# A change to a kernel

A Trainium2 kernel in raw Bass. Each change is traced through the code before it is run; then its result is given, and at the end why.

## The inputs

From the reference program:

~~~python
kernel_name = 'mk_hybrid_d1_jaxref_r8_1bf10c'
~~~

The reference program's inputs, by name, type and shape:

~~~text
L0_attn_a_x: float32 [4, 1024, 128]
L0_attn_a_W_kv: float32 [128, 32]
L0_attn_a_g_kv: float32 [32]
L0_attn_a_W_kdec: float32 [32, 128]
L0_attn_a_W_vdec: float32 [32, 128]
L0_attn_a_W_q: float32 [128, 64]
L0_attn_a_W_qdec: float32 [64, 128]
L0_attn_a_W_krope: float32 [128, 512]
L0_attn_a_W_qrope: float32 [64, 512]
L0_attn_a_W_o: float32 [128, 128]
L0_attn_b_time_decay: float32 [128]
L0_attn_b_time_first: float32 [128]
L0_attn_b_time_mix: float32 [128]
L0_attn_b_Wk: float32 [128, 128]
L0_attn_b_Wv: float32 [128, 128]
L0_attn_b_Wr: float32 [128, 128]
L0_attn_b_Wo: float32 [128, 128]
L0_ffn_W1: float32 [512, 128]
L0_ffn_b1: float32 [512]
L0_ffn_W2: float32 [128, 512]
L0_ffn_b2: float32 [128]
~~~

## The kernel

This version passes the check below. Parts that the changes do not touch are left out, as marked.

~~~python
import numpy as np
import concourse.bass as bass
from concourse import mybir
from contextlib import ExitStack
F32 = mybir.dt.float32
F32R = mybir.dt.float32r
BF16 = mybir.dt.bfloat16
ALU = mybir.AluOpType
ACT = mybir.ActivationFunctionType
AX = mybir.AxisListType
P = 128
B, T, C = 4, 1024, 128
NB = T // P
H = 512
NHEAD, HD, ROPE = 16, 8, 32
QR, KVR = 64, 32
G, HG = 4, 4
SCALE = float(1.0 / np.sqrt(np.float32(HD + ROPE)))
RMS_EPS, LN_EPS = 1e-6, 1e-5
NEVER = -3.0e38
NTERM = 3 * (HD + ROPE)
MROW = NTERM
VW = 32
ARING = 3
PRING = 8
STEPS = [(1, j) for j in range(NB)] + [(0, j) for j in range(NB // 2)]
NSTEP = len(STEPS)
PIECES = ([(h, i, 1) for h in range(HG) for i in range(NB // 2, NB)]
          + [(h, i, 0) for h in range(HG) for i in range(NB)])
NEED_FIRST_HALF = HG * NB // 2
NPIECE = len(PIECES)
SHARE = [8, 5, 5, 5, 5, 4, 3, 3, 4, 4, 2, 0]
LAST_SHARE = max(t for t in range(NSTEP) if SHARE[t])
assert sum(SHARE) == NPIECE and NPIECE % ARING == 0
UNITS = [("q", 1), ("k", 1), ("q", 0), ("k", 0)]
UNIT_STEP = {1: 0, 2: 1, 3: 2, 4: 3}
NDMA = 12
FF = 4 * C
NF = FF // P
NCH = 4
CHUNKS = B * T // H
PER_BATCH = T // H
NUNIT = 3 * CHUNKS
K_CLAMP, K_EPS = 60.0, 1e-16
BY_ACT = 1
NFIRST, NCONST, NLOAD = 6, 6, 10 + NF
SETUP = 4
TURN_AT = (6, 8)
def pieces_at(t):
    start = sum(SHARE[:t])
    return list(range(start, start + SHARE[t]))
def misc_uses(g, last):
    at = {t: [] for t in range(NSTEP)}
    rope_on = not (last and g >= 2)
    if rope_on:
        for t, u in UNIT_STEP.items():
            at[t].append(("rope", u))
# ... lines 58 to 77 left out
    def __init__(self, keys, start, per, b):
        self.at = {}
        n = list(start)
        for use, key in enumerate(keys):
            bank = use % 2
            n[bank] += 1
            self.at[key] = (bank, b * per[bank] + n[bank])
        self.end = tuple(n)
    def __call__(self, *key):
        return self.at[key]
def build_program(nc, x, W_kv, g_kv, W_kdec, W_vdec, W_q, W_qdec, W_krope, W_qrope, W_o, time_decay, time_first, time_mix,
                  Wk, Wv, Wr, Wo, W1, b1, W2, b2, tables, out):
    with ExitStack() as ctx:
        def sb(name, shape, dt=F32):
            return ctx.enter_context(nc.sbuf_tensor(name, shape, dt))
        def sem(name):
            return ctx.enter_context(nc.semaphore(name))
        def view(base, at, *shape):
            size = int(np.prod(shape))
            flat = base[:] if len(base.shape) == 2 else base[:].rearrange("p a b -> p (a b)" if len(base.shape) == 3
                                                                          else "p a b c -> p (a b c)")
            part = flat[:, at:at + size]
            if len(shape) == 1:
                return part
            if len(shape) == 2:
                return part.rearrange("p (a b) -> p a b", a=shape[0])
            return part.rearrange("p (a b c) -> p a b c", a=shape[0], b=shape[1])
# ... lines 105 to 139 left out
        xs = sb("xs", [P, B * NB, C])
# ... lines 141 to 165 left out
        b1_col = sb("b1_col", [P, NF])
        b2_col = sb("b2_col", [P, 1])
        cols_in = sb("cols_in", [P, 3])
        rate = sb("rate", [P, 1])
        decay = sb("decay", [P, 1])
        first_w = sb("first_w", [P, 1])
        unmix = sb("unmix", [P, 1])
        eps_col = sb("eps_col", [P, 1])
        st = sb("st", [P, 2, NCH, 6])
        mv2 = sb("mv2", [P, 2, NCH, 2])
        ve = sb("ve", [P, 2, NCH])
        rs = sb("rs", [P, 2, NCH])
        xh = view(swp, 0, 2, NCH, C)
        xT_hi = view(cont_hi, 0, 2, H)
        xT_lo = view(cont_lo, 0, 2, H)
        hid = view(probs, 0, NF, H)
        hid_hi = view(qs[0], 0, 2, NF, H)
        hid_lo = view(ks[0], 0, 2, NF, H)
        yT = view(oT, 0, H)
        xw = view(v_now, 0, 2, 1 + H)
        sk = view(v_now, 2 * (1 + H), 2, 1 + H)
        skv = view(v_now, 4 * (1 + H), 2, 1 + H)
        kmin, ek, sig, kv = (view(probs, (NF + n) * H, H) for n in range(4))
        wkv0, wkv = (view(xT, n * H, H) for n in range(2))
        wk0, wk = (view(v_next, n * H, H) for n in range(2))
        rec, mixed = (view(swp, (2 + n) * H, H) for n in range(2))
        def bank(name):
            return ctx.enter_context(nc.psum_tensor(name, [P, H], F32))
# ... lines 194 to 231 left out
        loads = sem("loads")
        ones_ready = sem("ones_ready")
        edge_ready = sem("edge_ready")
        abs_sum = sem("abs_sum")
        abs_total = sem("abs_total")
        tern = sem("tern")
        turned = sem("turned")
        w_ready = sem("w_ready")
        col_step = sem("col_step")
        unmix_ready = sem("unmix_ready")
        stat_step = sem("stat_step")
        rs_ready = sem("rs_ready")
        xh_ready = sem("xh_ready")
        t_full = sem("t_full")
        t_read = sem("t_read")
        lo_ready = sem("lo_ready")
        u_full = sem("u_full")
        gelu_done = sem("gelu_done")
        hi_ready = sem("hi_ready")
        act_hi = sem("act_hi")
        hid_split = sem("hid_split")
        last_split = sem("last_split")
        y_full = sem("y_full")
        y_read = sem("y_read")
        z_full = sem("z_full")
# ... lines 257 to 272 left out
        def lin(b, per, c):
            return b * per + c
        def after(b, g, per, k):
            return b * (G * per) + (g * per + k + 1)
        def nxt(b, g, by):
            return (b + 1, g + by - G) if g + by >= G else (b, g + by)
        def first(b, g=0):
            return isinstance(b, int) and b == 0 and g == 0
# ... lines 281 to 285 left out
        def body_keys(last):
            keys = [(*k, g) for g in range(G) for ks_ in misc_uses(g, last).values() for k in ks_]
            return keys + [("turn_end", 0, 0), ("hT", 0, 0), ("hT", 1, 0), ("wo", 0, 0), ("wo", 1, 0)]
        n_body = len(body_keys(False))
        def body_count(b, last):
            return Count(body_keys(last), prologue.end, ((n_body + 1) // 2, n_body // 2), b)
        def split(eng, b, g, u):
            n = after(b, g, 4, u)
            if isinstance(b, int) and n <= 4:
                eng.wait_ge(first_split, n)
            else:
                eng.wait_ge(rope_split, n - 4)
        def full(eng, use):
            eng.wait_ge(misc_full[use[0]], use[1])
            return misc[use[0]]
        def read(eng, use):
            eng.wait_ge(misc_read[use[0]], use[1])
        finals = body_count(B - 1, True)
        def high_ready(eng, n, f):
            if f < NF - BY_ACT:
                eng.wait_ge(hi_ready, (NF - BY_ACT) * n + f + 1)
            else:
                eng.wait_ge(act_hi, BY_ACT * n + f - (NF - BY_ACT) + 1)
        def split_done(eng, n, f):
            if f < NF - 1:
                eng.wait_ge(hid_split, (NF - 1) * n + f + 1)
            else:
                eng.wait_ge(last_split, n + 1)
        def phase(u):
            return u // CHUNKS
        def is_ff(u):
            return 0 <= u < NUNIT and phase(u) != 1
        def is_rwkv(u):
            return 0 <= u < NUNIT and phase(u) == 1
        def ff_before(u):
            return min(u, CHUNKS) + max(u - 2 * CHUNKS, 0)
        def rw_before(u):
            return min(max(u - CHUNKS, 0), CHUNKS)
        def banks_before(u):
            return NF * ff_before(u) + 3 * rw_before(u)
# ... lines 326 to 328 left out
            def take(use):
                bank, n = use
                if not (isinstance(n, int) and n == 1):
                    pe.wait_ge(misc_read[bank], n - 1)
                return misc[bank]
            def give(ins, use):
                ins.then_inc(misc_full[use[0]], 1)
# ... lines 336 to 364 left out
            def rope_unit(gg, u, use):
                name, k = UNITS[u]
                ps = take(use)
                w, src = (w_qrope, qT) if name == "q" else (w_krope, xT)
                give(nc.tensor.matmul(ps[:, :], w[:, gg, :], src[:, k * H:(k + 1) * H], start=True, stop=True), use)
# ... lines 370 to 384 left out
            def turn_max(b, g, use):
                ps = take(use)
                pe.wait_ge(max_joined, after(b, g, 1, 0))
                give(nc.tensor.transpose(ps[0:HG * NB, 0:P], mx[:, 0, :, :].rearrange("p h i -> p (h i)"), ident[:]), use)
# ... lines 389 to 419 left out
            def turn_half(b, g, c, use):
                ps = take(use)
                pe.wait_ge(acc_out, lin(b, 2 * G, 2 * g + 2 - c))
                for i in range(4):
                    ins = nc.tensor.transpose(ps[:, i * P:(i + 1) * P], oT[:, c, i * P:(i + 1) * P], ident[:])
                give(ins, use)
# ... lines 426 to 469 left out
            def body(b, last):
                count = body_count(b, last)
                for g in range(G):
                    stage(b, g, last, count)
                values(b, G - 1, NSTEP - 1)
                if last:
                    pe.wait_ge(w_ready, 4)
                    turn_rows(1)
                turn_half(b, G - 1, 0, count("turn_end", 0, 0))
                if last:
                    pe.wait_ge(w_ready, 5)
                    hidden(0)
                for k in range(2):
                    use = count("hT", k, 0)
                    ps = take(use)
                    read(pe, count("turn_end", 0, 0))
                    for i in range(4):
                        ins = nc.tensor.transpose(ps[:, i * P:(i + 1) * P], heads[:, 4 * k + i, :], ident[:])
                    give(ins, use)
                for k in range(2):
                    use = count("wo", k, 0)
                    ps = take(use)
                    read(pe, count("hT", k, 0))
                    for i in range(4):
                        at = (4 * k + i) * P
                        ins = nc.tensor.matmul(ps[:, i * P:(i + 1) * P], headsT[:, at:at + P], w_o[:],
                                               start=True, stop=True)
                    give(ins, use)
            def turn_rows(u):
                pe.wait_ge(xh_ready, u + 1)
                if u >= 2:
                    pe.wait_ge(t_read, u - 1)
                    if is_ff(u - 2):
                        pe.wait_ge(lo_ready, ff_before(u - 2) + 1)
                for i in range(NCH):
                    ins = nc.tensor.transpose(t_ps[u % 2][:, i * P:(i + 1) * P], xh[:, u % 2, i, :], ident[:])
                ins.then_inc(t_full, 1)
            def free_bank(u, f):
                if u > 0 and is_ff(u - 1):
                    pe.wait_ge(gelu_done, NF * ff_before(u - 1) + f + 1)
                elif is_rwkv(u - 1) and f < 3:
                    if f == 0:
                        pe.wait_ge(kmin_done, rw_before(u - 1) + 1)
                    elif f == 1:
                        pe.wait_ge(kv_done, rw_before(u - 1) + 1)
                    else:
                        pe.wait_ge(sig_done, rw_before(u - 1) + 1)
            def hidden(u):
                pe.wait_ge(lo_ready, ff_before(u) + 1)
                for f in range(NF):
                    free_bank(u, f)
                    nc.tensor.matmul(u_ps[f][:, :], w1T[:, f, :], xT_hi[:, u % 2, :], start=True, stop=False)
                    nc.tensor.matmul(u_ps[f][:, :], w1T[:, f, :], xT_lo[:, u % 2, :], start=False, stop=True).then_inc(u_full, 1)
            def outputs(u):
                n = ff_before(u)
                split_done(pe, n, NF - 2)
                split_done(pe, n, NF - 1)
                if n > 0:
                    pe.wait_ge(y_read, n)
                for f in range(NF):
                    nc.tensor.matmul(y_ps[:, :], w2T[:, f, :], hid_hi[:, u % 2, f, :], start=(f == 0), stop=False)
                    ins = nc.tensor.matmul(y_ps[:, :], w2T[:, f, :], hid_lo[:, u % 2, f, :], start=False, stop=(f == NF - 1))
                ins.then_inc(y_full, 1)
            def turn_outputs(u):
                pe.wait_ge(y_read, ff_before(u) + 1)
                if u > 0:
                    pe.wait_ge(added, u)
                for i in range(NCH):
                    ins = nc.tensor.transpose(z_ps[:, i * P:(i + 1) * P], yT[:, i * P:(i + 1) * P], ident[:])
                ins.then_inc(z_full, 1)
            def kvr(u):
                n = rw_before(u)
                pe.wait_ge(t_read, u + 1)
                if n % PER_BATCH:
                    pe.wait_ge(edge_moved, n // PER_BATCH + 1)
                for f in range(3):
                    free_bank(u, f)
                    nc.tensor.matmul(u_ps[f][:, :], w_own[:, f, :], xw[:, u % 2, 1:1 + H], start=True, stop=False)
                    nc.tensor.matmul(u_ps[f][:, :], w_former[:, f, :], xw[:, u % 2, 0:H], start=False, stop=True).then_inc(u_full, 1)
            def project(u):
                pe.wait_ge(pool_step, 3 * (rw_before(u) + 1))
                pe.wait_ge(added, u)
                for i in range(NCH):
                    ins = nc.tensor.matmul(z_ps[:, i * P:(i + 1) * P], mixed[:, i * P:(i + 1) * P], wrT[:, 3, :],
                                           start=True, stop=True)
                ins.then_inc(z_full, 1)
            def setup(t):
                if t == 1:
                    pe.wait_ge(ones_ready, 2)
                    for m in range(2):
                        pe.wait_ge(abs_sum, m + 1)
                        nc.tensor.matmul(a_ps[0][:, m:m + 1], ones[:], wsum[:, m:m + 1], start=True, stop=True).then_inc(abs_total, 1)
                if t == 3:
                    pe.wait_ge(loads, 16 * NLOAD)
                    for f in range(NF):
                        ins = nc.tensor.transpose(a_ps[1][:, f * P:(f + 1) * P], wr_raw[:, f, :], ident[:])
                    ins.then_inc(turned, 1)
                for m, w, to in ((0, w1, a_ps[2]), (1, w2, a_ps[0])):
                    if t == TURN_AT[m]:
                        pe.wait_ge(tern, 8 * (m + 1))
                        for f in range(NF):
                            ins = nc.tensor.transpose(to[:, f * P:(f + 1) * P], w[:, f, :], ident[:])
                        ins.then_inc(turned, 1)
                if t == NSTEP - 1:
                    pe.wait_ge(w_ready, 1)
                    turn_rows(0)
# ... lines 576 to 615 left out
        def _(act):
            def prep(bn, name, k, use):
# ... lines 618 to 631 left out
                elif name == "kvT":
                    nc.scalar.activation(kvT[:, cols], ps[0:KVR, :], ACT.Copy, scale=g_col[:, 0:1]).then_inc(free, 1)
                elif name == "v":
                    nc.scalar.activation(v_next[:, 4 * k:4 * k + 4, :].rearrange("p i c -> p (i c)"), ps[:, :],
# ... lines 636 to 639 left out
            def rope_rows(b, g, u, use):
                name, k = UNITS[u]
                x_ = 0 if name == "q" else 1
                cols = slice(k * H, (k + 1) * H)
                ps = full(act, use)
                if not first(b, g):
                    split(act, b, g, u - 4)
                nc.scalar.activation(raw[:, x_, cols], ps[:, :], ACT.Copy).then_inc(misc_read[use[0]], 1)
            def exponential(b, g, t, h):
                c, j = STEPS[t]
                n = 4 * t + h
                lo = max(c * H, j * P) - c * H
                act.wait_ge(b_full, after(b, g, 4 * NSTEP, n))
                if h == 0 and not (g == 0 and t < 2):
                    act.wait_ge(pv_done, after(b, g, NSTEP, t - 2))
                nc.scalar.activation(probs[:, n % PRING, lo:H], b_ps[n % 2][:, lo:H], ACT.Exp,
                                     scale=SCALE).then_inc(probs_ready, 1)
            def copies(b, g, t, last, count):
                br, gr = nxt(b, g, 2)
                for name, k in misc_uses(g, last)[t]:
                    if name == "rope":
                        rope_rows(br, gr, k, count(name, k, g))
                    else:
                        prep(b + 1, name, k, count(name, k, g))
            def body(b, last):
                count = body_count(b, last)
                for g in range(G):
                    for t in range(NSTEP):
                        for h in range(HG):
                            exponential(b, g, t, h)
                        copies(b, g, t, last, count)
                        if last and g == G - 1 and t == 0:
                            act.wait_ge(loads, 16 * NLOAD)
                            nc.scalar.activation(rate[:], cols_in[:, 0:1], ACT.Exp).then_inc(col_step, 1)
                            act.wait_ge(col_step, 1)
                            nc.scalar.activation(decay[:], rate[:], ACT.Exp, scale=-1.0).then_inc(col_step, 1)
                            nc.scalar.activation(first_w[:], cols_in[:, 1:2], ACT.Exp).then_inc(col_step, 1)
                if last:
                    for k in range(2):
                        act.wait_ge(half_in[k], 16 * NDMA * G * B)
                    take_rows(0)
                for k in range(2):
                    use = count("hT", k, 0)
                    ps = full(act, use)
                    nc.scalar.activation(headsT[:, k * H:(k + 1) * H], ps[:, :], ACT.Copy).then_inc(misc_read[use[0]], 1)
            def take_rows(u):
                act.wait_ge(t_full, u + 1)
                if is_ff(u):
                    if u >= 2 and is_ff(u - 2):
                        act.wait_ge(u_full, banks_before(u - 1))
                    nc.scalar.activation(xT_hi[:, u % 2, :], t_ps[u % 2][:, :], ACT.Copy).then_inc(t_read, 1)
                else:
                    n = rw_before(u)
                    if n >= 2:
                        act.wait_ge(u_full, banks_before(u - 1))
                        if n % PER_BATCH == 0:
                            act.wait_ge(edge_moved, n // PER_BATCH)
                    nc.scalar.activation(xw[:, u % 2, 1:1 + H], t_ps[u % 2][:, :], ACT.Copy).then_inc(t_read, 1)
                    if n % PER_BATCH:
                        act.wait_ge(t_read, u)
                        nc.scalar.activation(xw[:, u % 2, 0:1], xw[:, 1 - u % 2, H:1 + H], ACT.Copy).then_inc(edge_moved, 1)
            def gelus(u):
                n = ff_before(u)
                for f in range(NF):
                    act.wait_ge(u_full, banks_before(u) + f + 1)
                    if n > 0:
                        split_done(act, n - 1, f)
                    if f >= NF - BY_ACT:
                        if n >= 2:
                            act.wait_ge(y_full, n - 1)
                        nc.scalar.activation(hid_hi[:, u % 2, f, :], u_ps[f][:, :], ACT.Gelu, bias=b1_col[:, f:f + 1]).then_inc(act_hi, 1)
                    nc.scalar.activation(hid[:, f, :], u_ps[f][:, :], ACT.Gelu, bias=b1_col[:, f:f + 1]).then_inc(gelu_done, 1)
            def out_rows_(u):
                n = ff_before(u)
                act.wait_ge(y_full, n + 1)
                if n > 0:
                    act.wait_ge(z_full, u)
                nc.scalar.activation(yT[:, :], y_ps[:, :], ACT.Identity, bias=b2_col[:, 0:1]).then_inc(y_read, 1)
            def rwkv_maps(u):
                n = rw_before(u)
                act.wait_ge(kmin_done, n + 1)
                if n > 0:
                    act.wait_ge(kv_done, n)
                    act.wait_ge(scanned, 2 * n)
                    act.wait_ge(wk_now, n)
                nc.scalar.activation(ek[:, :], kmin[:, :], ACT.Exp).then_inc(exp_done, 1)
                act.wait_ge(exp_done, n + 1)
                if n > 0:
                    act.wait_ge(wk_ready, n)
                nc.scalar.activation(wk0[:, :], ek[:, :], ACT.Identity, bias=eps_col[:, 0:1], scale=first_w[:, 0:1]).then_inc(wk_now, 1)
                act.wait_ge(kv_done, n + 1)
                if n > 0:
                    act.wait_ge(pool_step, 3 * n - 2)
                nc.scalar.activation(wkv0[:, :], kv[:, :], ACT.Copy, scale=first_w[:, 0:1]).then_inc(wkv_now, 1)
                act.wait_ge(u_full, banks_before(u) + 3)
                if n > 0:
                    act.wait_ge(pool_step, 3 * n)
                nc.scalar.activation(sig[:, :], u_ps[2][:, :], ACT.Sigmoid).then_inc(sig_done, 1)
# ... lines 738 to 759 left out
            act.wait_ge(weights_ordered, 4 * G)
            for b in range(B - 1):
                body(b, False)
            body(B - 1, True)
            act.wait_ge(col_step, 3)
            act.wait_ge(ones_ready, 2)
            act.wait_ge(pv_done, NSTEP * G * B)
            for u in range(NUNIT + 1):
                if u + 1 < NUNIT:
                    take_rows(u + 1)
                if u == 7:
                    act.wait_ge(edge_ready, 3)
                if is_ff(u):
                    gelus(u)
                elif is_rwkv(u):
                    rwkv_maps(u)
                if is_ff(u - 1):
                    out_rows_(u - 1)
        @block.vector
        def _(dve):
            def ln_stats(bn):
                dve.wait_ge(x_in[bn], 16)
                for i in range(NB):
                    ins = nc.vector.bn_stats(stats[:, i, :], xs[:, bn * NB + i, :])
                ins.then_inc(ln_step, 1)
                dve.wait_ge(ln_step, lin(bn, 4, 1))
                for i in range(NB):
                    ins = nc.vector.bn_aggr(mv[:, i, :], stats[:, i, :])
                ins.then_inc(ln_step, 1)
                dve.wait_ge(ln_step, lin(bn, 4, 2))
                nc.vector.tensor_scalar(var_eps[:], mv[:, :, 1], LN_EPS, None, ALU.add).then_inc(ln_step, 1)
            def ln_apply(bn):
                dve.wait_ge(rstd_ready, lin(bn, 2, 1))
                for i in range(NB):
                    ins = nc.vector.tensor_scalar(xn[:, i, :], xs[:, bn * NB + i, :], mv[:, i, 0:1], rstd[:, i:i + 1],
                                                  ALU.subtract, ALU.mult)
                ins.then_inc(ln_step, 1)
            def kv_squares(bn, use):
                ps = full(dve, use)
                nc.vector.tensor_copy(kvn[:].rearrange("p i r -> p (i r)"), ps[:, 0:NB * KVR]).then_inc(misc_read[use[0]], 1)
                read(dve, use)
                nc.vector.tensor_tensor(kvsq[:], kvn[:], kvn[:], ALU.mult).then_inc(kv_step, 1)
                dve.wait_ge(kv_step, lin(bn, 4, 1))
                nc.vector.tensor_reduce(kvss[:], kvsq[:], AX.X, ALU.add).then_inc(kv_step, 1)
                dve.wait_ge(kv_step, lin(bn, 4, 2))
                nc.vector.tensor_scalar(kvms[:], kvss[:], 1.0 / KVR, RMS_EPS, ALU.mult, ALU.add).then_inc(kv_step, 1)
            def kv_apply(bn):
                dve.wait_ge(rstd_ready, lin(bn, 2, 2))
                for i in range(NB):
                    ins = nc.vector.tensor_scalar(kvn[:, i, :], kvn[:, i, :], kvr[:, i:i + 1], None, ALU.mult)
                ins.then_inc(kv_step, 1)
            def content_low(bn, name, k, use):
                x_ = 0 if name == "qc" else 1
                cols = slice(k * H, (k + 1) * H)
                dve.wait_ge(cont_rounded, lin(bn, 4, 2 * x_ + k + 1))
                ps = misc[use[0]]
                nc.vector.tensor_tensor(cont_lo[:, x_, cols], ps[:, :], cont_hi[:, x_, cols].bitcast(F32),
                                        ALU.subtract).then_inc(misc_read[use[0]], 1)
            def set_v(bn, use):
                read(dve, use)
                nc.vector.tensor_copy(v_now[:, :, :, 0:HD], v_next[:].rearrange("p i (h d) -> p i h d", d=HD)).then_inc(v_set, 1)
# ... lines 821 to 834 left out
            def join_max(b, g):
                dve.wait_ge(max_done, after(b, g, NPIECE, NPIECE - 1))
                half = NB // 2
                nc.vector.tensor_tensor(mx[:, 0, :, half:NB], mx[:, 0, :, half:NB], mx[:, 1, :, half:NB],
                                        ALU.max).then_inc(max_joined, 1)
            def split_max(b, g, use):
                ps = full(dve, use)
                if not first(b, g):
                    dve.wait_ge(m_in, after(b, g, 32, -1))
                nc.vector.tensor_copy(m_hi, ps[0:HG * NB, 0:P]).then_inc(max_rounded, 1)
                dve.wait_ge(max_rounded, after(b, g, 1, 0))
                nc.vector.tensor_tensor(m_lo, ps[0:HG * NB, 0:P], m_hi.bitcast(F32),
                                        ALU.subtract).then_inc(misc_read[use[0]], 1)
            def copy_acc(b, g, c):
                dve.wait_ge(pv_done, after(b, g, NSTEP, NB - 1 if c == 1 else NSTEP - 1))
                nc.vector.tensor_copy(oT[:, c, :], acc[:, :]).then_inc(acc_out, 1)
            def normalise(b, g, c, use):
                ps = full(dve, use)[:, :].rearrange("p (i h v) -> p i h v", i=4, v=VW)
                nc.vector.reciprocal(rsum[:, c, :, :], ps[:, :, :, HD]).then_inc(rsum_ready, 1)
                dve.wait_ge(rsum_ready, lin(b, 2 * G, 2 * g + 2 - c))
                w = HG * HD
                dst = heads[:, 4 * c:4 * c + 4, g * w:(g + 1) * w].rearrange("p i (h d) -> p i h d", d=HD)
                nc.vector.tensor_tensor(dst, ps[:, :, :, 0:HD],
                                        rsum[:, c, :, :].unsqueeze(3).broadcast_to([P, 4, HG, HD]),
                                        ALU.mult).then_inc(misc_read[use[0]], 1)
            def stats_of(u):
                n = u % CHUNKS
                if phase(u) == 0:
                    read(dve, body_count(n // PER_BATCH, n // PER_BATCH == B - 1)("wo", n % PER_BATCH, 0))
                else:
                    dve.wait_ge(added, u - CHUNKS + 1)
                for i in range(NCH):
                    ins = nc.vector.bn_stats(st[:, u % 2, i, :], xs[:, n * NCH + i, :])
                ins.then_inc(stat_step, 1)
                dve.wait_ge(stat_step, 3 * u + 1)
                for i in range(NCH):
                    ins = nc.vector.bn_aggr(mv2[:, u % 2, i, :], st[:, u % 2, i, :])
                ins.then_inc(stat_step, 1)
                dve.wait_ge(stat_step, 3 * u + 2)
                nc.vector.tensor_scalar(ve[:, u % 2, :], mv2[:, u % 2, :, 1], LN_EPS, None, ALU.add).then_inc(stat_step, 1)
            def apply(u):
                n = u % CHUNKS
                dve.wait_ge(rs_ready, u + 1)
                if u >= 2:
                    dve.wait_ge(t_full, u - 1)
                for i in range(NCH):
                    ins = nc.vector.tensor_scalar(xh[:, u % 2, i, :], xs[:, n * NCH + i, :], mv2[:, u % 2, i, 0:1],
                                                  rs[:, u % 2, i:i + 1], ALU.subtract, ALU.mult)
                ins.then_inc(xh_ready, 1)
            def low_rows(u):
                dve.wait_ge(t_read, u + 1)
                if u >= 2 and is_ff(u - 2):
                    dve.wait_ge(u_full, banks_before(u - 1))
                nc.vector.tensor_tensor(xT_lo[:, u % 2, :], t_ps[u % 2][:, :], xT_hi[:, u % 2, :].bitcast(F32),
                                        ALU.subtract).then_inc(lo_ready, 1)
            def hidden_high(u):
                n = ff_before(u)
                for f in range(NF - BY_ACT):
                    dve.wait_ge(gelu_done, NF * n + f + 1)
                    if n >= 2:
                        dve.wait_ge(y_full, n - 1)
                    nc.vector.tensor_copy(hid_hi[:, u % 2, f, :], hid[:, f, :]).then_inc(hi_ready, 1)
            def hidden_last_low(u):
                n = ff_before(u)
                f = NF - 1
                dve.wait_ge(gelu_done, NF * n + f + 1)
                if n >= 2:
                    dve.wait_ge(y_full, n - 1)
                nc.vector.tensor_tensor(hid_lo[:, u % 2, f, :], hid[:, f, :], hid_hi[:, u % 2, f, :].bitcast(F32),
                                        ALU.subtract).then_inc(last_split, 1)
            def add(u):
                n = u % CHUNKS
                dve.wait_ge(z_full, u + 1)
                rows = xs[:, n * NCH:(n + 1) * NCH, :].rearrange("p i c -> p (i c)")
                nc.vector.tensor_tensor(rows, z_ps[:, :], rows, ALU.add).then_inc(added, 1)
            def clamp(u):
                n = rw_before(u)
                dve.wait_ge(u_full, banks_before(u) + 1)
                if n > 0:
                    dve.wait_ge(exp_done, n)
                nc.vector.tensor_scalar(kmin[:, :], u_ps[0][:, :], K_CLAMP, None, ALU.min).then_inc(kmin_done, 1)
            def rwkv_sums(u):
                n = rw_before(u)
# ... lines 918 to 927 left out
                if n > 0:
                    dve.wait_ge(wkv_now, n)
                    dve.wait_ge(scanned, 2 * n)
                nc.vector.tensor_tensor(kv[:, :], u_ps[1][:, :], ek[:, :], ALU.mult).then_inc(kv_done, 1)
                rate_ = decay[:, 0:1].broadcast_to([P, H])
                if n >= 2:
                    dve.wait_ge(wk_ready, n - 1)
                    dve.wait_ge(pool_step, 3 * n - 5)
                nc.vector.tensor_tensor_scan(sk[:, p_, 1:1 + H], rate_, ek[:, :], start[0], ALU.mult, ALU.add).then_inc(scanned, 1)
                dve.wait_ge(kv_done, n + 1)
                nc.vector.tensor_tensor_scan(skv[:, p_, 1:1 + H], rate_, kv[:, :], start[1], ALU.mult, ALU.add).then_inc(scanned, 1)
            def rwkv_ratio(u):
                n = rw_before(u)
                dve.wait_ge(wk_ready, n + 1)
                if n > 0:
                    dve.wait_ge(pool_step, 3 * n - 1)
                nc.vector.reciprocal(rec[:, :], wk[:, :]).then_inc(rec_ready, 1)
# ... lines 945 to 947 left out
                def step(k, ins):
                    ins.then_inc(tern, 1)
                    dve.wait_ge(tern, 8 * m + k)
# ... lines 951 to 958 left out
            def setup(t):
                if t == 0:
                    dve.wait_ge(loads, 16 * NLOAD)
                    for m, w in enumerate((w1, w2)):
                        nc.vector.tensor_reduce(wsum[:, m:m + 1], w[:], AX.XY, ALU.add, apply_absolute_value=True).then_inc(abs_sum, 1)
                    nc.vector.tensor_scalar(unmix[:], cols_in[:, 2:3], -1.0, 1.0, ALU.mult, ALU.add).then_inc(unmix_ready, 1)
                if t == 2:
                    ternary(0, w1)
                if t == 4:
                    ternary(1, w2)
                    dve.wait_ge(turned, 1)
                    nc.vector.tensor_copy(wrT[:].rearrange("p a c -> p (a c)"), a_ps[1][:, :]).then_inc(w_ready, 1)
                    dve.wait_ge(w_ready, 1)
                    dve.wait_ge(unmix_ready, 1)
                    nc.vector.tensor_scalar(w_own[:], wrT[:, 0:3, :], cols_in[:, 2:3], None, ALU.mult).then_inc(w_ready, 1)
                    nc.vector.tensor_scalar(w_former[:], wrT[:, 0:3, :], unmix[:, 0:1], None, ALU.mult).then_inc(w_ready, 1)
                    for k in range(2):
                        dve.wait_ge(half_in[k], 16 * NDMA * G * B)
                for m, w, bank_ in ((0, w1T, a_ps[2]), (1, w2T, a_ps[0])):
                    if t == TURN_AT[m]:
                        dve.wait_ge(turned, 2 + m)
                        nc.vector.tensor_copy(w[:].rearrange("p a c -> p (a c)"), bank_[:, :]).then_inc(w_ready, 1)
                if t == 8:
                    stats_of(0)
                if t == 9:
                    apply(0)
                    stats_of(1)
            def body(b, last):
                count = body_count(b, last)
                for g in range(G):
                    more = not (last and g == G - 1)
                    ba, ga = nxt(b, g, 1)
                    br, gr = nxt(b, g, 2)
                    for t in range(NSTEP):
                        if t == LAST_SHARE + 1 and more:
                            join_max(ba, ga)
                        if t == 1 and g > 0:
                            copy_acc(b, g - 1, 0)
                        if t == 3 and g > 0:
                            normalise(b, g - 1, 0, count("turn", 0, g))
                        if t == 9:
                            copy_acc(b, g, 1)
                        if t == 11:
                            normalise(b, g, 1, count("turn", 1, g))
                        if not last and (g, t) == (0, 3):
                            ln_stats(b + 1)
                        if not last and (g, t) == (1, 0):
                            ln_apply(b + 1)
                        if not last and (g, t) == (1, 8):
                            kv_squares(b + 1, count("kv", 0, 1))
                        if not last and (g, t) == (1, 9):
                            kv_apply(b + 1)
                        if not last and g == 2 and t in (6, 7):
                            for k in range(2):
                                name = "qc" if t == 6 else "kc"
                                content_low(b + 1, name, k, count(name, k, 2))
                        if more:
                            for n in pieces_at(t):
                                maximum(ba, ga, n)
                        if last and g == G - 1:
                            setup(t)
                    if more:
                        split_max(ba, ga, count("max", 0, g))
                if last:
                    apply(1)
                copy_acc(b, G - 1, 0)
                if last:
                    low_rows(0)
                normalise(b, G - 1, 0, count("turn_end", 0, 0))
                if not last:
                    set_v(b + 1, count("v", 1, 2))
                for k in range(2):
                    use = count("wo", k, 0)
                    ps = full(dve, use)
                    at = b * NB + 4 * k
                    rows = xs[:, at:at + 4, :].rearrange("p i c -> p (i c)")
                    nc.vector.tensor_tensor(rows, ps[:, :], rows, ALU.add).then_inc(misc_read[use[0]], 1)
            def rope_first(u, use):
# ... lines 1037 to 1043 left out
                for to, at in ((0, P // 2), (P // 2, 0)):
                    nc.vector.tensor_tensor(swp[to:to + P // 2, x_, cols], raw[at:at + P // 2, x_, cols],
                                            sin[at:at + P // 2, cols], ALU.mult).then_inc(first_mul, 1)
                dve.wait_ge(first_mul, 5 * u + 2)
                nc.vector.tensor_tensor(r, r, cos[:, cols], ALU.mult).then_inc(first_mul, 1)
                dve.wait_ge(first_mul, 5 * u + 3)
                nc.vector.tensor_tensor(r, r, s, ALU.add).then_inc(first_mul, 1)
# ... lines 1051 to 1053 left out
                nc.vector.tensor_tensor(rope_lo[:, x_, cols], r, rope_hi[:, x_, cols].bitcast(F32),
                                        ALU.subtract).then_inc(first_split, 1)
            nc.vector.memset(heads[0:2, :, :], -1.0).then_inc(setup_done, 1)
            nc.vector.memset(future_strip[:, 0:H - P], 0.0).then_inc(setup_done, 1)
# ... lines 1058 to 1080 left out
                body(b, False)
            body(B - 1, True)
            dve.wait_ge(pv_done, NSTEP * G * B)
            for t_ in (xw, sk, skv):
                nc.vector.memset(t_[:, 0, 0:1], 0.0).then_inc(edge_ready, 1)
            dve.wait_ge(col_step, 3)
            stats_of(2)
            for u in range(NUNIT + 2):
                if is_ff(u + 1):
                    low_rows(u + 1)
                if is_rwkv(u):
                    clamp(u)
                if u + 2 < NUNIT:
                    apply(u + 2)
                if u + 3 < NUNIT:
                    stats_of(u + 3)
                if is_ff(u):
                    hidden_high(u)
                elif is_rwkv(u):
                    rwkv_sums(u)
                if u > 1:
                    add(u - 2)
                if is_ff(u):
                    hidden_last_low(u)
                elif is_rwkv(u):
                    rwkv_ratio(u)
        @block.gpsimd
        def _(pool):
            def power(bn, which):
                if which == 0:
                    pool.wait_ge(ln_step, lin(bn, 4, 3))
                    nc.gpsimd.tensor_tensor(rstd[:], var_eps[:], half_neg[:], ALU.pow).then_inc(rstd_ready, 1)
                else:
                    pool.wait_ge(kv_step, lin(bn, 4, 3))
                    nc.gpsimd.tensor_tensor(kvr[:], kvms[:], half_neg[:], ALU.pow).then_inc(rstd_ready, 1)
                pool.wait_ge(rstd_ready, lin(bn, 2, which + 1))
            def rope(b, g, u, use):
                name, k = UNITS[u]
                x_ = 0 if name == "q" else 1
                cols = slice(k * H, (k + 1) * H)
                r, s = raw[:, x_, cols], swp[:, x_, cols]
                read(pool, use)
                if not ((b, g) == (0, 1) and u == 0):
                    split(pool, b, g, u - 1)
                for n, (to, at) in enumerate(((0, P // 2), (P // 2, 0))):
                    if n == 1:
                        pool.wait_ge(rope_mul, after(b, g, 16, 4 * u - 16))
                    nc.gpsimd.tensor_tensor(swp[to:to + P // 2, x_, cols], raw[at:at + P // 2, x_, cols],
                                            sin[at:at + P // 2, cols], ALU.mult).then_inc(rope_mul, 1)
                pool.wait_ge(rope_mul, after(b, g, 16, 4 * u - 15))
                nc.gpsimd.tensor_tensor(r, r, cos[:, cols], ALU.mult).then_inc(rope_mul, 1)
                pool.wait_ge(rope_mul, after(b, g, 16, 4 * u - 14))
                nc.gpsimd.tensor_tensor(r, r, s, ALU.add).then_inc(rope_mul, 1)
                if True:
                    pool.wait_ge(half_in[k], after(b, g, 16 * NDMA, -1))
                pool.wait_ge(rope_mul, after(b, g, 16, 4 * u - 13))
                nc.gpsimd.tensor_scalar(rope_hi[:, x_, cols], r, 1.0, 0.0, ALU.mult, ALU.add).then_inc(rope_rounded, 1)
                pool.wait_ge(rope_rounded, after(b, g, 4, u - 4))
                nc.gpsimd.tensor_tensor(rope_lo[:, x_, cols], r, rope_hi[:, x_, cols].bitcast(F32),
                                        ALU.subtract).then_inc(rope_split, 1)
            def body(b, last):
                count = body_count(b, last)
                for g in range(G):
                    br, gr = nxt(b, g, 2)
                    for u in range(4):
                        if not last and (g, u) == (0, 2):
                            power(b + 1, 0)
                        if not last and (g, u) == (1, 3):
                            power(b + 1, 1)
                        if not (last and g >= 2):
                            rope(br, gr, u, count("rope", u, g))
            def unit_power(u):
                pool.wait_ge(stat_step, 3 * u + 3)
                nc.gpsimd.tensor_tensor(rs[:, u % 2, :], ve[:, u % 2, :], half_neg[:, 0:NCH], ALU.pow).then_inc(rs_ready, 1)
            def hidden_low(u):
                n = ff_before(u)
                for f in range(NF - 1):
                    pool.wait_ge(gelu_done, NF * n + f + 1)
                    high_ready(pool, n, f)
                    if n >= 2:
                        pool.wait_ge(y_full, n - 1)
                    nc.gpsimd.tensor_tensor(hid_lo[:, u % 2, f, :], hid[:, f, :], hid_hi[:, u % 2, f, :].bitcast(F32),
                                            ALU.subtract).then_inc(hid_split, 1)
            def rwkv_products(u):
                n = rw_before(u)
                p_ = u % 2
                pool.wait_ge(scanned, 2 * n + 1)
                pool.wait_ge(wk_now, n + 1)
                if n > 0:
                    pool.wait_ge(rec_ready, n)
                nc.gpsimd.tensor_tensor(wk[:, :], wk0[:, :], sk[:, p_, 0:H], ALU.add).then_inc(wk_ready, 1)
                pool.wait_ge(scanned, 2 * n + 2)
                pool.wait_ge(wkv_now, n + 1)
                if n > 0:
                    pool.wait_ge(pool_step, 3 * n)
                nc.gpsimd.tensor_tensor(wkv[:, :], wkv0[:, :], skv[:, p_, 0:H], ALU.add).then_inc(pool_step, 1)
                pool.wait_ge(rec_ready, n + 1)
                pool.wait_ge(pool_step, 3 * n + 1)
                nc.gpsimd.tensor_tensor(wkv[:, :], wkv[:, :], rec[:, :], ALU.mult).then_inc(pool_step, 1)
                pool.wait_ge(sig_done, n + 1)
                pool.wait_ge(pool_step, 3 * n + 2)
                if n > 0:
                    pool.wait_ge(z_full, u)
                nc.gpsimd.tensor_tensor(mixed[:, :], wkv[:, :], sig[:, :], ALU.mult).then_inc(pool_step, 1)
            nc.gpsimd.memset(half_neg[:], -0.5).then_inc(ones_set, 1)
            nc.gpsimd.memset(v_now[:], 1.0).then_inc(ones_set, 1)
            pool.wait_ge(ones_set, 2)
            power(0, 0)
            power(0, 1)
            pool.wait_ge(table_in, 16)
            for u in range(4):
                rope(0, 1, u, prologue("rope", u, 1))
            for b in range(B - 1):
                body(b, False)
            body(B - 1, True)
            nc.gpsimd.memset(ones[:], 1.0).then_inc(ones_ready, 1)
            nc.gpsimd.memset(eps_col[:], K_EPS).then_inc(ones_ready, 1)
            pool.wait_ge(ones_ready, 2)
            unit_power(0)
            unit_power(1)
            unit_power(2)
            for u in range(NUNIT + 1):
                if u + 3 < NUNIT:
                    unit_power(u + 3)
                if is_ff(u):
                    hidden_low(u)
                elif is_rwkv(u):
                    rwkv_products(u)
        @block.sync
        def _(sp):
            def load_x(bn):
                rows = slice(bn * NB, (bn + 1) * NB)
                sp.dma_start(xs[:, rows, :], x_rows[:, rows, :]).then_inc(x_in[bn], 16)
            def load_weights():
                for dst, src in ((w1[:], W1.rearrange("(c p) d -> p c d", p=P)),
                                 (w2[:], W2.rearrange("d (c f) -> d c f", f=P)),
                                 *[(b1_col[:, f:f + 1], b1[f * P:(f + 1) * P].rearrange("(p o) -> p o", o=1)) for f in range(NF)], (b2_col[:], b2.rearrange("(p o) -> p o", o=1)),
                                 (wr_raw[:, 0, :], Wk), (wr_raw[:, 1, :], Wv), (wr_raw[:, 2, :], Wr), (wr_raw[:, 3, :], Wo),
                                 (cols_in[:, 0:1], time_decay.rearrange("(p o) -> p o", o=1)),
                                 (cols_in[:, 1:2], time_first.rearrange("(p o) -> p o", o=1)),
                                 (cols_in[:, 2:3], time_mix.rearrange("(p o) -> p o", o=1))):
                    sp.dma_start(dst, src).then_inc(loads, 16)
            def fill(b, g, k):
                split(sp, b, g, 1 if k == 1 else 3)
                q, kk = qs[g % 2], ks[g % 2]
                cols = slice(k * H, (k + 1) * H)
                w = HG * HD
                for x_, dst, order in ((0, q, (0, 0, 1)), (1, kk, (0, 1, 0))):
                    for n, low in enumerate(order):
                        r = (rope_lo if low else rope_hi)[:, x_, cols]
                        c = (cont_lo if low else cont_hi)[g * w:(g + 1) * w, x_, cols]
                        sp.dma_start(dst[ROPE * n:ROPE * (n + 1), :, cols].bitcast(F32), r.bitcast(F32)).then_inc(half_in[k], 16)
                        r0 = 3 * ROPE + HD * n
                        sp.dma_start(dst[r0:r0 + HD, :, cols].bitcast(F32), c.bitcast(F32)).then_inc(half_in[k], 16)
            def fill_max(b, g, use):
                read(sp, use)
                q = qs[g % 2]
                sp.dma_start(q[MROW:MROW + 1, :, :].bitcast(F32), m_hi.bitcast(F32)).then_inc(m_in, 16)
                sp.dma_start(q[MROW + 1:MROW + 2, :, :].bitcast(F32), m_lo.bitcast(F32)).then_inc(m_in, 16)
            def body(b, last):
                count = body_count(b, last)
                for g in range(G):
                    ba, ga = nxt(b, g, 1)
                    br, gr = nxt(b, g, 2)
                    if last and g == 2:
                        split(sp, b, 3, 3)
                        load_weights()
                    if not (last and g >= 2):
                        if g == 2:
                            read(sp, count("kc", 1, 2))
                        sp.wait_ge(b_full, after(b, g, 4 * NSTEP, 4 * NB - 1))
                        fill(br, gr, 1)
                    if not (last and g == G - 1):
                        fill_max(ba, ga, count("max", 0, g))
                    if not (last and g >= 2):
                        sp.wait_ge(b_full, after(b, g, 4 * NSTEP, 4 * NSTEP - 1))
                        fill(br, gr, 0)
# ... lines 1258 to 1289 left out
def shape_tables():
    inv_freq = 1.0 / 10000.0 ** (np.arange(0, ROPE, 2, dtype=np.float32) / ROPE)
    freqs = np.outer(np.arange(T, dtype=np.float32), inv_freq)
    emb = np.concatenate([freqs, freqs], -1).astype(np.float32)
    sign = np.where(np.arange(ROPE) < ROPE // 2, 1.0, -1.0).astype(np.float32)[:, None]
    cos = np.repeat(np.cos(emb).T, HG, 0)
    sin = np.repeat(np.sin(emb).T * sign, HG, 0)
    future = np.where(np.arange(P)[None, :] > np.arange(P)[:, None], -3.0e38, 0.0)
    return np.concatenate([cos, sin, np.eye(P), future, future.T], 1).astype(np.float32)
_INS = ["L0_attn_a_x", "L0_attn_a_W_kv", "L0_attn_a_g_kv", "L0_attn_a_W_kdec", "L0_attn_a_W_vdec", "L0_attn_a_W_q",
# ... lines 1300 to 1302 left out
def kernel(**inputs):
# ... lines 1304 to 1307 left out
    for name in _INS + _INS2:
        a = np.ascontiguousarray(inputs[name])
        arrays[name] = a
        aps[name] = nc.dram_tensor(name, a.shape, mybir.dt.from_np(a.dtype), kind="ExternalInput").ap()
    arrays["tables"] = shape_tables()
    tables = nc.dram_tensor("tables", arrays["tables"].shape, F32, kind="ExternalInput").ap()
    out = nc.dram_tensor("out", (B, T, C), F32, kind="ExternalOutput").ap()
# ... lines 1315 to 1318 left out
~~~

## The check

Each version is built for the chip and then run in the instruction-level simulator with its race detector on. The run must end, and the outputs must be finite and agree with the reference within bounds. A version can fail by a data race, a semaphore race, a deadlock, NaN or inf, wrong values, a read of memory that it has not written, or a refusal by the build. The simulator fills memory that was never written with NaN and refuses most reads of bytes that still belong to an earlier tile.

## Change 1, to the kernel above

~~~diff
--- before.py
+++ after.py
@@ -42,7 +42,7 @@
 PER_BATCH = T // H
 NUNIT = 3 * CHUNKS
 K_CLAMP, K_EPS = 60.0, 1e-16
-BY_ACT = 1
+BY_ACT = 0
 NFIRST, NCONST, NLOAD = 6, 6, 10 + NF
 SETUP = 4
 TURN_AT = (6, 8)
@@ -175,6 +175,8 @@
         mv2 = sb("mv2", [P, 2, NCH, 2])
         ve = sb("ve", [P, 2, NCH])
         rs = sb("rs", [P, 2, NCH])
+        minus_mean = sb("minus_mean", [P, 2, NCH])
+        shift = sb("shift", [P, 2, NCH])
         xh = view(swp, 0, 2, NCH, C)
         xT_hi = view(cont_hi, 0, 2, H)
         xT_lo = view(cont_lo, 0, 2, H)
@@ -241,6 +243,7 @@
         unmix_ready = sem("unmix_ready")
         stat_step = sem("stat_step")
         rs_ready = sem("rs_ready")
+        shift_ready = sem("shift_ready")
         xh_ready = sem("xh_ready")
         t_full = sem("t_full")
         t_read = sem("t_read")
@@ -674,6 +677,9 @@
                             act.wait_ge(col_step, 1)
                             nc.scalar.activation(decay[:], rate[:], ACT.Exp, scale=-1.0).then_inc(col_step, 1)
                             nc.scalar.activation(first_w[:], cols_in[:, 1:2], ACT.Exp).then_inc(col_step, 1)
+                        if last and g == G - 1 and t >= NSTEP - 2:
+                            split(act, b, 3, 3)
+                            apply(t - (NSTEP - 2))
                 if last:
                     for k in range(2):
                         act.wait_ge(half_in[k], 16 * NDMA * G * B)
@@ -682,6 +688,15 @@
                     use = count("hT", k, 0)
                     ps = full(act, use)
                     nc.scalar.activation(headsT[:, k * H:(k + 1) * H], ps[:, :], ACT.Copy).then_inc(misc_read[use[0]], 1)
+            def apply(u):
+                n = u % CHUNKS
+                act.wait_ge(shift_ready, u + 1)
+                if u >= 2:
+                    act.wait_ge(t_full, u - 1)
+                for i in range(NCH):
+                    ins = nc.scalar.activation(xh[:, u % 2, i, :], xs[:, n * NCH + i, :], ACT.Identity,
+                                               bias=shift[:, u % 2, i:i + 1], scale=rs[:, u % 2, i:i + 1])
+                ins.then_inc(xh_ready, 1)
             def take_rows(u):
                 act.wait_ge(t_full, u + 1)
                 if is_ff(u):
@@ -773,6 +788,8 @@
                     gelus(u)
                 elif is_rwkv(u):
                     rwkv_maps(u)
+                if u + 2 < NUNIT:
+                    apply(u + 2)
                 if is_ff(u - 1):
                     out_rows_(u - 1)
         @block.vector
@@ -871,16 +888,10 @@
                     ins = nc.vector.bn_aggr(mv2[:, u % 2, i, :], st[:, u % 2, i, :])
                 ins.then_inc(stat_step, 1)
                 dve.wait_ge(stat_step, 3 * u + 2)
+                if u >= 2:
+                    dve.wait_ge(shift_ready, u - 1)
+                nc.vector.tensor_scalar(minus_mean[:, u % 2, :], mv2[:, u % 2, :, 0], -1.0, None, ALU.mult)
                 nc.vector.tensor_scalar(ve[:, u % 2, :], mv2[:, u % 2, :, 1], LN_EPS, None, ALU.add).then_inc(stat_step, 1)
-            def apply(u):
-                n = u % CHUNKS
-                dve.wait_ge(rs_ready, u + 1)
-                if u >= 2:
-                    dve.wait_ge(t_full, u - 1)
-                for i in range(NCH):
-                    ins = nc.vector.tensor_scalar(xh[:, u % 2, i, :], xs[:, n * NCH + i, :], mv2[:, u % 2, i, 0:1],
-                                                  rs[:, u % 2, i:i + 1], ALU.subtract, ALU.mult)
-                ins.then_inc(xh_ready, 1)
             def low_rows(u):
                 dve.wait_ge(t_read, u + 1)
                 if u >= 2 and is_ff(u - 2):
@@ -981,7 +992,6 @@
                 if t == 8:
                     stats_of(0)
                 if t == 9:
-                    apply(0)
                     stats_of(1)
             def body(b, last):
                 count = body_count(b, last)
@@ -1019,8 +1029,6 @@
                             setup(t)
                     if more:
                         split_max(ba, ga, count("max", 0, g))
-                if last:
-                    apply(1)
                 copy_acc(b, G - 1, 0)
                 if last:
                     low_rows(0)
@@ -1090,8 +1098,6 @@
                     low_rows(u + 1)
                 if is_rwkv(u):
                     clamp(u)
-                if u + 2 < NUNIT:
-                    apply(u + 2)
                 if u + 3 < NUNIT:
                     stats_of(u + 3)
                 if is_ff(u):
@@ -1151,7 +1157,11 @@
                             rope(br, gr, u, count("rope", u, g))
             def unit_power(u):
                 pool.wait_ge(stat_step, 3 * u + 3)
+                if u >= 2:
+                    pool.wait_ge(xh_ready, u - 1)
                 nc.gpsimd.tensor_tensor(rs[:, u % 2, :], ve[:, u % 2, :], half_neg[:, 0:NCH], ALU.pow).then_inc(rs_ready, 1)
+                pool.wait_ge(rs_ready, u + 1)
+                nc.gpsimd.tensor_tensor(shift[:, u % 2, :], minus_mean[:, u % 2, :], rs[:, u % 2, :], ALU.mult).then_inc(shift_ready, 1)
             def hidden_low(u):
                 n = ff_before(u)
                 for f in range(NF - 1):
~~~

### Trace

1. The hunks in order:
   - `BY_ACT = 0` alters who writes `hid_hi` and the counts on `hi_ready`, `act_hi`.
   - New `minus_mean`, `shift`, each [P, 2, 4] F32.
   - New semaphore `shift_ready`.
   - ACT's last body gains `split(act, b, 3, 3)` and `apply(0)`, `apply(1)` at t = 10, 11.
   - ACT gains `apply(u)`, writing `xh` from `xs`, `shift`, `rs`.
   - ACT's main loop gains `apply(u + 2)` before `out_rows_`.
   - DVE `stats_of` gains a wait and the `minus_mean` write; DVE `apply` and its three kinds of call go.
   - Pool `unit_power` gains two waits and the `shift` product.

2. `BY_ACT = 0`, the counts. `high_ready` takes its first arm for all f in 0..3 and waits `hi_ready` for 4n + f + 1. `hidden_high` now loops `range(4)`, one increment each, so unit n ends at 4n + 4. In `gelus`, `f >= NF - BY_ACT` is `f >= 4`, never true; `act_hi` gets no increment from there, and its arm in `high_ready` is unreachable. Pool's wait for n = 1, f = 2 is 7, which is the third copy of that unit. Counts agree.

3. `BY_ACT = 0`, the data of slice 3. The writer of `hid_hi[:, u % 2, 3, :]` used to be ACT, issued just before the `hid` activation that increments `gelu_done`. `hidden_last_low` waits `gelu_done` for 4n + 4, so it was covered by that increment. Now the writer is `nc.vector.tensor_copy(hid_hi[:, u % 2, f, :], hid[:, f, :]).then_inc(hi_ready, 1)` at f = 3. Does anything make DVE wait for that copy before it reads the slice?
   - DVE at u = 0: `low_rows(1)`, then `stats_of(3)`, then four copies, each behind `gelu_done` 1, 2, 3, 4.
   - `if u > 1` is false, so no `add` is issued.
   - `hidden_last_low(0)` waits `gelu_done` for 4, already met before the f = 3 copy issued. n = 0, so `y_full` is not waited on.
   - It then reads `hid_hi[:, 0, 3, :]` with no wait on `hi_ready`.

   The Trainium skill's Vector engine page says the drain between consecutive DVE operations does not make a same-engine read-after-write safe, and that a semaphore, or one operation between, removes the stale read. At u = 0 there is neither. The kernel's own habit agrees: `dve.wait_ge(max_rounded, ...)`, `dve.wait_ge(rsum_ready, ...)`, `dve.wait_ge(kv_done, n + 1)` each stand between a DVE write and its DVE read. This pair is unordered.

4. Other trips of that pair. u = 1: again no `add`, `hidden_last_low(1)` waits `gelu_done` 8, then `n >= 2` is false; the same hole. At u = 2, `add(0)` stands between, with `z_full` 1; that increment comes from unit 0 and does not depend on the f = 3 copy of unit 2, so no semaphore orders the pair there either. Last feed-forward unit, u = 23, n = 15: `add(21)` and `y_full` 14 also concern earlier units. The hole occurs on every feed-forward trip, with an operation between from u = 2 on.

5. `split(act, b, 3, 3)`. Count: `after(3, 3, 4, 3)` = 48 + 16 = 64, so the wait is `rope_split` ≥ 60. Pool ropes units for (0,2) through (3,3), 14 steps of 4 = 56 after `rope(0, 1, ...)` gives 4 more: 60 in all. Is it met before ACT needs it? Pool's last rope comes in the last body at g = 1, while ACT waits at g = 3. It closes the reuse of `swp` by `xh`, since that wait covers Pool's last reads and writes of `swp`.

6. First `apply` on ACT, as a possible deadlock. `apply(0)` at t = 10 waits `shift_ready` 1. Pool gives it after `stat_step` 3 from DVE `stats_of(0)` at t = 8, whose "wo" use is of batch 0, long done. `apply(1)` needs `stat_step` 6 from t = 9, where DVE's `copy_acc` waits only for `pv_done` of step 7; ACT has issued exponentials through t = 11 by then. PE's `turn_rows(0)` at t = 11 needs `xh_ready` 1, given at ACT's t = 10, which needs nothing of PE's t = 11. `stage` is left out, so PE's position within a step is not seen; the printed waits form no cycle.

7. Main-loop `apply(u + 2)`. At u = 0 it waits `shift_ready` 3 and `t_full` 1. Pool's `unit_power(2)` runs before its loop: `stat_step` 9 from DVE's `stats_of(2)`, `xh_ready` 1 from ACT's t = 10. At u = 10: `shift_ready` 13, `unit_power(12)` at Pool's trip 9, needing `xh_ready` 11, that is `apply(10)` from ACT's trip 8, and `stats_of(12)` from DVE's trip 9, needing `added` 5. At u = 21, the last: `apply(23)` waits 24; Pool issues it at trip 20. Moving `out_rows_` behind it adds no circle through these waits; PE's main loop is among the omitted lines.

8. Buffer reuse.
   - `rs` and `shift`: Pool waits `xh_ready` u − 1 before overwriting the slot `apply(u - 2)` read.
   - `minus_mean` and `ve`: DVE waits `shift_ready` u − 1, after Pool's reads for u − 2.
   - `shift` reads `rs` on Pool after `pool.wait_ge(rs_ready, u + 1)`.
   - `xh`: ACT waits `t_full` u − 1, after PE's transpose of that slot.
   - `xs`: `add(u)` waits `z_full`, downstream of `xh_ready` for the same unit.

9. The unmarked `minus_mean` write. It has no increment; the following `ve` instruction carries `stat_step`. Can Pool see `stat_step` 3u + 3 early? DVE is strict first-in first-out by the skill's PSUM page, and these grouped writes use the last instruction's increment. `mv2` is read after `stat_step` 3u + 2. No overtaking found.

10. Legality and values. ACT Identity with [P, 1] bias and scale has a printed precedent with a scale pointer and bias pointer in `wk0`. `shift` = −mean·rs, so scale·x + shift equals (x − mean)·rs up to rounding. Growth is 64 bytes per partition.

11. Weighing. The reworked norm path traces clean in the printed lines. The fault is the slice-3 pair from step 3: DVE writes `hid_hi` and reads it back without `hi_ready`, first at u = 0, on every schedule. Nothing earlier fails in the trace. A race detector that requires a semaphore for such pairs should report it there; the residual doubt is whether same-queue DVE order satisfies it. Forecast: a data race on `hid_hi` between the f = 3 copy and `hidden_last_low`.

Verdict before the run: it fails with a data race (chance of passing: 12 in 100).

### Result

The version failed with a data race.

~~~text
RaceCondition: Single-core race (core 0)
READ(qs0) without proper synchronization with prior op WRITE(qs0) which is DVE instruction #1701, but this READ is only synchronized with DVE instructions through #1695.
Prior Instruction I-11066 : DVE TensorCopy wait:S[gelu_done]>=4 out=[dt.float32r@qs0_set+1536:[[4096, 128], [1, 512]]] in=[dt.float32@probs_set+1536:[[4096, 128], [1, 512]]]  update:S[hi_ready]++1
Current Instruction I-11068 : DVE TensorTensor wait:S[gelu_done]>=4 out=[dt.float32r@ks0_set+1536:[[4096, 128], [1, 512]]] in=[dt.float32@probs_set+1536:[[4096, 128], [1, 512]], dt.float32@qs0_set+1536:[[4096, 128], [1, 512]]] op=AluOpType.subtract  update:S[last_split]++1
~~~

## Trying a fix

Step 3 of the trace found this fault. I-11066 is the f = 3 copy, which writes `hid_hi` slice 3 in `qs0` and increments `hi_ready`; I-11068 is `hidden_last_low(0)`, which reads it behind `gelu_done` 4 alone. The read needs a wait for that copy's own increment.

~~~diff
--- before.py
+++ after.py
@@ -910,4 +910,5 @@
                 f = NF - 1
                 dve.wait_ge(gelu_done, NF * n + f + 1)
+                high_ready(dve, n, f)
                 if n >= 2:
                     dve.wait_ge(y_full, n - 1)
~~~

With `BY_ACT = 0` the added call waits `hi_ready` for 4n + 4, the increment of the f = 3 copy. DVE issues all four copies before this read, so the wait cannot block itself, and it applies to every feed-forward unit. The copy's read of `hid` comes before `last_split`, for which ACT waits. No memory or count changes. The remaining risk is a second fault in the moved `apply`, hidden behind this one; its printed waits trace clean. Chance of passing: 85 in 100.

The patched version passed the check.

The pass confirms that a wait on `hi_ready` for 4n + 4 orders the f = 3 copy before the read; the patched version was not run on a chip. It cures the fault with no more order than the pair needs, and gives up no part of the change: `BY_ACT = 0` and the ACT `apply` stay. The forecast's doubt about a second fault behind this one was not borne out.

## Why change 1 failed

The deciding rule is that queue order on DVE does not make a read after a DVE write safe, which the Trainium skill's Vector engine page states; the race detector accepts the pair only when a wait or an explicit drain orders it. Before the change ACT wrote slice 3 ahead of the `hid` activation that raises `gelu_done`, so one wait stood for both. That page measured stale values where the next operation used a [P, 1] statistic just written as its scalar operand, and where it read the tail of the tile just written; this read takes all 512 columns as a tensor input, so stale values on a chip at u = 0 and 1 are not settled.

The trace in hindsight. Step 3 decided it. Step 5 recounts correctly: 14 steps of 4 = 56, 60 in all, with Pool's last rope in the last body at g = 1. Step 4 recounts too: u = 23 gives n = 15 and `y_full` 14. The failing run settles step 11's doubt: queue order on DVE did not satisfy the detector. Step 6 rested partly on `stage`, and step 7 on PE's main loop, both left out. The patched version keeps those `apply` calls where the change put them, and its run ended without a deadlock. It also keeps the write of step 9, and no race was reported there.

To carry over. When a change moves the writer of a slice to another engine, the reader's own included, check that some wait before the read covers the new write's completion, since the old wait may have covered only the old writer.
